# A change to a kernel

A Trainium2 kernel in Tile for eight cores. Each change is traced through the code before it is run; then its result is given, and at the end why.

## The inputs

From the reference program:

~~~python
kernel_name = 'mk_hybrid_d1_jaxref_r8_6f90a3'
~~~

The reference program's inputs, by name, type and shape, before any split over the cores:

~~~text
L0_attn_a_x: bfloat16 [4, 1024, 128]
L0_attn_a_w_attn: bfloat16 [256, 128]
L0_attn_a_b_attn: bfloat16 [256]
L0_attn_a_w_k2: bfloat16 [128, 128]
L0_attn_a_b_k2: bfloat16 [128]
L0_attn_a_w_proj: bfloat16 [128, 128]
L0_attn_a_b_proj: bfloat16 [128]
L0_attn_b_W_in: bfloat16 [128, 512]
L0_attn_b_conv_w: bfloat16 [256, 1, 4]
L0_attn_b_conv_b: bfloat16 [256]
L0_attn_b_W_x: bfloat16 [256, 96]
L0_attn_b_W_dt: bfloat16 [64, 256]
L0_attn_b_b_dt: bfloat16 [256]
L0_attn_b_A_log: bfloat16 [256, 16]
L0_attn_b_D: bfloat16 [256]
L0_attn_b_W_out: bfloat16 [256, 128]
L0_ffn_sw1: bfloat16 [128, 256]
L0_ffn_sw2: bfloat16 [128, 256]
L0_ffn_sw3: bfloat16 [256, 128]
L0_ffn_ew1: bfloat16 [8, 128, 256]
L0_ffn_ew2: bfloat16 [8, 128, 256]
L0_ffn_ew3: bfloat16 [8, 256, 128]
L0_ffn_rw: bfloat16 [128, 8]
L0_ffn_rb: bfloat16 [8]
~~~

## The kernel

This version passes the check below. Parts that the changes do not touch are left out, as marked.

~~~python
import contextlib
import numpy as np
from concourse import mybir, bass
from concourse.libnrt import PhysicalAddress
from concourse.kernels.custom_comms.operand import DstId, remote_transfer
from concourse.kernels.custom_comms.subchip_allgather import plan
A = mybir.ActivationFunctionType
O = mybir.AluOpType
BF, HF, F32, U32 = mybir.dt.bfloat16, mybir.dt.float16, mybir.dt.float32, mybir.dt.uint32
T, D = 1024, 128
LS = [256, 512, 256]
NCH = len(LS)
ST = [sum(LS[:c]) for c in range(NCH)]
SC = 8.0 ** -0.5
def input_shard_spec():
    return {
        "L0_attn_a_x": (("core_a", "core_b"), None, None),
        "L0_attn_a_w_k2": ("hbm", None),
        "L0_attn_a_b_k2": ("hbm",),
        "L0_attn_b_W_dt": (None, "hbm"),
        "L0_attn_b_b_dt": ("hbm",),
        "L0_attn_b_A_log": ("hbm", None),
        "L0_attn_b_D": ("hbm",),
    }
class K:
    pass
def kernel(tc, ins, outs):
    nc = tc.nc
    V, S, G, PE = nc.vector, nc.scalar, nc.gpsimd, nc.tensor
    i_ = lambda n: ins["L0_" + n]
    k = K()
    with contextlib.ExitStack() as st:
        P = st.enter_context(tc.sbuf_pool(name="sb", bufs=1))
        PS = st.enter_context(tc.psum_pool(name="ps", bufs=1))
        DR = st.enter_context(tc.tile_pool(name="dr", bufs=1, space=bass.MemoryType.DRAM))
        def sb(name, shape, dt=HF, bufs=1):
            return P.tile(shape, dt, tag=name, name=name, bufs=bufs)
        def pt_(tag, bufs, shape=None, dt=F32):
            return PS.tile(shape or [128, 512], dt, tag=tag, name=tag, bufs=bufs)
        def pv():
            return pt_("pv", 1)
        def ab(dt=F32):
            return pt_("ab", 6, [128, 512] if dt == F32 else [128, 1024], dt)
        def acc():
            return pt_("acc", 1)
        def exp_table():
            if k.table != "exp":
                S.preload_act_table_set("natural_log_exp_and_others")
                k.table = "exp"
        def silu_table():
            if k.table != "silu":
                S.preload_act_table_set("silu_and_others")
                k.table = "silu"
# ... lines 54 to 61 left out
        def send(slot, src_of, dst_of):
            for arm in tc.SwitchCoreId([mybir.EngineType.Pool], n=128):
                me = plan(2, 0)[arm.pa.phys]
                tr = []
                for d, w in enumerate(me.writes):
                    pa = PhysicalAddress.from_phys(w.dst)
                    tr.append(remote_transfer(
                        dst_ids=[DstId(rid=pa.rid, pnc=pa.pnc)], dma_engine_mask=w.engines,
                        remote_sem=cc.sems[slot].sem, src=src_of(d), dst=dst_of(me.rank)))
                cc.remote_dma_fused(tr)
# ... lines 72 to 81 left out
        blk = (ii[:, None] // 32 == ii[None] // 32) & (ii[:, None] % 32 < 8) & (ii[None] % 32 < 8)
# ... lines 83 to 188 left out
        G.memset(nhalf[:], -0.5)
        def rstd(mv, ve, n, act=False):
            if act:
                exp_table()
                S.activation(ve[:, 0:n], mv[:, 0:n, 1], A.Ln, bias=epsc[:])
                S.activation(ve[:, 0:n], ve[:, 0:n], A.Exp, scale=-0.5)
                return
            V.tensor_scalar(ve[:, 0:n], mv[:, 0:n, 1], 1e-5, None, op0=O.add)
            G.tensor_tensor(ve[:, 0:n], ve[:, 0:n], nhalf[:, 0:n], op=O.pow)
        wpad = sb("wpad", [128, 3, 256], BF)
        selb = sb("selb", [64, 256], BF)
        def weights():
            V.tensor_copy(selb[:], sel)
            k.wps = ab(), ab()
            for m in range(3):
                PE.matmul(k.wps[m // 2][:, (m % 2) * 256:(m % 2) * 256 + 256], lhsT=wnat[:, m, :], rhs=selb[:], start=True, stop=True)
        def weights2():
            V.tensor_copy(wpad[:, 0:2, :].rearrange("p a b -> p (a b)"), k.wps[0][:])
            S.copy(wpad[:, 2, :], k.wps[1][:, 0:256])
        bcol = sb("bcol", [128, 2, 3], F32)
        bt = sb("bt", [128, 2], F32)
        def biases():
            ps = ab()
            for g in range(2):
                PE.matmul(ps[:, 3 * g:3 * g + 3], lhsT=selb[:, g * 128:(g + 1) * 128], rhs=bnat[:], start=(g == 0), stop=(g == 1))
            V.tensor_copy(bcol[:], ps[:, 0:6].rearrange("p (g m) -> p g m", g=2))
            V.tensor_scalar(bcol[:, :, 1], bcol[:, :, 1], row8, None, op0=O.add)
            V.tensor_scalar(bt[:], bcol[:, :, 2], 0.01 * SC, None, op0=O.mult)
        sq = sb("sq", [64, 2, D], F32)
        nr_ = sb("nr_", [64, 2], F32)
        half = sb("half", [64, 2], F32)
        G.memset(half[:], 0.5)
        def bound1():
            V.tensor_tensor(sq[:], wnat[:, 0:2, :], wnat[:, 0:2, :], op=O.mult)
            V.tensor_reduce(nr_[:], sq[:], axis=mybir.AxisListType.X, op=O.add)
            G.tensor_tensor(nr_[:], nr_[:], half[:], op=O.pow)
        def bound2():
            ba_ = sb("ba_", [64, 2], F32)
            pr_ = sb("pr_", [64, 1], F32)
            V.scalar_tensor_tensor(ba_[:], bnat[:, 0:2], -1.0, bnat[:, 0:2], op0=O.mult, op1=O.max)
            V.scalar_tensor_tensor(nr_[:], nr_[:], 11.32, ba_[:], op0=O.mult, op1=O.add)
            V.tensor_tensor(pr_[:], nr_[:, 0:1], nr_[:, 1:2], op=O.mult)
            k.pr = pr_
        def bound3():
            pr_ = k.pr
            mb = sb("mb", [1, 1], F32)
            fl = sb("fl", [1, 1], mybir.dt.int32)
            ps = ab()
            PE.matmul(ps[0:1, 0:8], lhsT=pr_[:], rhs=headsel, start=True, stop=True)
            V.tensor_reduce(mb[:], ps[0:1, 0:8], axis=mybir.AxisListType.X, op=O.max)
            V.tensor_scalar(fl[:], mb[:], 60.0 / SC, None, op0=O.is_gt)
            k.fl = fl
        def flag():
            k.flag = nc.values_load(k.fl[0:1, 0:1], engines=(mybir.EngineType.PE, mybir.EngineType.DVE), min_val=0, max_val=1)
        def true_max(cs):
            with tc.If(k.flag > 0):
                nm = sb("nm", [128, 8, 32], HF)
                mrow = sb("mrow", [128, 8, 2], F32)
                V.memset(nm[:], 0.0)
                for t in range(ST[cs[0]] // 128, (ST[cs[-1]] + LS[cs[-1]]) // 128):
                    ts = slice(t * 128, t * 128 + 128)
                    w = (t + 1) * 128
                    for h in range(8):
                        g, j = h // 4, h % 4
                        rows = slice(32 * j, 32 * j + 8)
                        for i, o in enumerate(range(0, w, 512)):
                            n = min(512, w - o)
                            ps = ab()
                            PE.matmul(ps[:, 0:n], lhsT=qT[rows, g, ts], rhs=kT[rows, g, o:o + n], start=True, stop=True, tile_position=(32 * j, 0))
                            if o + n == w:
                                V.scalar_tensor_tensor(ps[:, n - 128:n], strict, -1e30, ps[:, n - 128:n], op0=O.mult, op1=O.add)
                            V.tensor_reduce(mrow[:, h, i:i + 1], ps[:, 0:n], axis=mybir.AxisListType.X, op=O.max)
                    V.tensor_reduce(mrow[:, :, 0], mrow[:, :, 0:(w + 511) // 512], axis=mybir.AxisListType.X, op=O.max)
                    V.tensor_scalar(nm[:, :, 8], mrow[:, :, 0], -1.0, None, op0=O.mult)
                    pt = ab(HF)
                    for g in range(2):
                        PE.transpose(pt[:, g * 128:(g + 1) * 128], nm[:, 4 * g:4 * g + 4, :].rearrange("p j i -> p (j i)"), idh)
                    V.tensor_tensor(qT[:, :, ts], qT[:, :, ts], pt[:, 0:256].rearrange("p (g t) -> p g t", g=2), op=O.add)
        xn = sb("xn", [128, 8, D])
        xnT = sb("xnT", [128, T + 1])
        qT = sb("qT", [128, 2, T])
        kT = sb("kT", [128, 2, T])
        qaT = sb("qaT", [128, 2, T])
        kaT = sb("kaT", [128, 2, T])
        katok = sb("katok", [128, 8, 256])
        vsh = sb("vsh", [128, 8, 64])
        k.S = None
        xst = sb("xst", [128, 8, 6], F32)
        xmv = sb("xmv", [128, 8, 2], F32)
        xve = sb("xve", [128, 8], F32)
        def xstats(lo, hi):
            a, b = lo // 128, hi // 128
            for t in range(a, b):
                V.bn_stats(xst[:, t, :], xt[:, t, :])
            for t in range(a, b):
                V.bn_aggr(xmv[:, t, :], xst[:, t, :])
        def xrstd(lo, hi):
            a, b = lo // 128, hi // 128
            rstd(xmv[:, a:b], xve[:, a:b], b - a)
        def xapply(lo, hi):
            a, n = lo // 128, (hi - lo) // 128
            ps = ab(HF)
            for t in range(a, a + n):
                V.tensor_scalar(xn[:, t, :], xt[:, t, :], xmv[:, t, 0:1], xve[:, t:t + 1], op0=O.subtract, op1=O.mult)
            for t in range(n):
                PE.transpose(ps[:, t * 128:(t + 1) * 128], xn[:, a + t, :], idh)
            V.tensor_copy(xnT[:, lo:hi], ps[:, 0:hi - lo])
        def qk(lo, hi):
            w = hi - lo
            for g in range(2):
                gs = slice(g * 128, g * 128 + 128)
                p1 = ab()
                PE.matmul(p1[:, 0:w], lhsT=wpad[:, 0, gs], rhs=xnT[:, lo:hi], start=True, stop=True)
                V.tensor_scalar(qT[:, g, lo:hi], p1[:, 0:w], bcol[:, g, 0:1], None, op0=O.add)
                p1 = ab()
                PE.matmul(p1[:, 0:w], lhsT=wpad[:, 1, gs], rhs=xnT[:, lo:hi], start=True, stop=True)
                S.activation(kT[:, g, lo:hi], p1[:, 0:w], A.Identity, bias=bcol[:, g, 1:2])
        def vproj(lo, hi):
            ps = ab()
            a, n = lo // 128, (hi - lo) // 128
            for t in range(n):
                PE.matmul(ps[:, t * 64:(t + 1) * 64], lhsT=xnT[:, lo + t * 128:lo + t * 128 + 128], rhs=vsel[:], start=(t == 0), stop=(t == n - 1))
            V.tensor_copy(vaug[:, a:a + n, :, 0:8], ps[:, 0:n * 64].rearrange("p (t h i) -> p t h i", t=n, h=8))
        def qaka(lo, hi):
            w = hi - lo
            for g in range(2):
                gs = slice(g * 128, g * 128 + 128)
                V.scalar_tensor_tensor(qaT[:, g, lo:hi], qT[:, g, lo:hi], 0.02, qT[:, g, lo:hi], op0=O.mult, op1=O.min)
                p2 = ab()
                PE.matmul(p2[:, 0:w], lhsT=wpad[:, 2, gs], rhs=xnT[:, lo:hi], start=True, stop=True)
                S.activation(kaT[:, g, lo:hi], p2[:, 0:w], A.Tanh, bias=bt[:, g:g + 1], scale=0.01 * SC)
                V.tensor_scalar(kaT[:, g, lo:hi], kaT[:, g, lo:hi], 0.5 * SC, 0.5 * SC, op0=O.mult, op1=O.add)
        def vshift(ts):
            ps = ab()
            for t in ts:
                o = t * 128 + 1
                PE.matmul(ps[:, (t - ts[0]) * 64:(t - ts[0] + 1) * 64], lhsT=xnT[:, o:o + 128], rhs=vsel[:], start=(t == ts[0]), stop=(t == ts[-1]))
            n = len(ts)
            V.tensor_copy(vsh[:, ts[0]:ts[0] + n, :], ps[:, 0:n * 64].rearrange("p (t f) -> p t f", t=n))
        def katoks(lo, hi):
            a, n = lo // 128, (hi - lo) // 128
            for g in range(2):
                ps = ab(HF)
                for t in range(n):
                    PE.transpose(ps[:, t * 128:(t + 1) * 128], kaT[:, g, lo + t * 128:lo + t * 128 + 128], idh)
                V.tensor_copy(katok[:, a:a + n, g * 128:(g + 1) * 128], ps[:, 0:n * 128].rearrange("p (t f) -> p t f", t=n))
        class Attn:
            def __init__(self, c):
                self.c, self.kb0, self.L, self.s0 = c, ST[c] // 128, LS[c], ST[c]
                kb0 = self.kb0
                if LS[c] == 512:
                    packs = [[(kb, 0)] for kb in range(kb0)] + [[(kb0, 0)], [(kb0 + 1, 1), (kb0 + 3, 3)], [(kb0 + 2, 2)]]
                else:
                    packs = [[(kb, 0), (kb + 1, 0)] for kb in range(0, kb0, 2)] + [[(kb0, 0), (kb0 + 1, 1)]]
                self.work = [(g, pk) for g in range(2) for pk in packs]
                self.i = 0
                self.pend = []
                self.y = [None, None]
                self.late = []
            def score(self):
                c, L, s0 = self.c, self.L, self.s0
                g, pk = self.work[self.i]
                self.i += 1
                off, segs = 0, []
                for kb, dq in pk:
                    segs.append((kb, dq, off, L - 128 * dq))
                    off += L - 128 * dq
                pts = [sb("pt", [128, 2, 512], BF, 4) for _ in range(2)]
                s_ = [ab() for _ in range(4)]
                for kb, dq, o, w in segs:
                    for j in range(4):
                        rows = slice(32 * j, 32 * j + 32)
                        PE.matmul(s_[j][:, o:o + w], lhsT=kT[rows, g, kb * 128:kb * 128 + 128],
                                  rhs=qT[rows, g, s0 + 128 * dq:s0 + L], start=True, stop=True, tile_position=(32 * j, 0))
                for j in range(4):
                    S.activation(pts[j // 2][:, j % 2, 0:off], s_[j][:, 0:off], A.Exp, scale=SC)
                for pt in pts:
                    for kb, dq, o, w in segs:
                        if kb >= self.kb0:
                            G.affine_select(out=pt[:, :, o:o + 128], in_=pt[:, :, o:o + 128], pattern=[[0, 2], [1, 128]],
                                            compare_op=O.is_ge, fill=0.0, base=0, channel_multiplier=-1)
                self.pend.append((g, pts, segs))
            def pvmm(self):
                g, pts, segs = self.pend.pop(0)
                first = self.y[g] is None
                if first:
                    self.y[g] = pv()
                last = self.kb0 + 2 if self.L == 512 else self.kb0 + 1
                for kb, dq, o, w in segs:
                    for j in range(4):
                        PE.matmul(self.y[g][32 * j:32 * j + 32, 128 * dq:self.L], lhsT=vaug[:, kb, 4 * g + j, :], rhs=pts[j // 2][:, j % 2, o:o + w],
                                  start=first, stop=(kb == last), tile_position=(0, 32 * j))
                    first = False
                if segs[-1][0] == last:
                    self.finish(g)
            def fin(self):
                while self.late:
                    self.late.pop(0)()
            def step(self, n=1):
                if k.table == "silu":
                    exp_table()
                for _ in range(n):
                    if self.i < len(self.work):
                        self.score()
                        self.fin()
                        if len(self.pend) > 1:
                            self.pvmm()
                    elif self.pend:
                        self.fin()
                        self.pvmm()
                    else:
                        self.fin()
            def gen(self):
                while self.i < len(self.work) or self.pend or self.late:
                    self.step(1)
                    yield
            def finish(self, g):
                kb0, L, n = self.kb0, self.L, self.L // 128
                ysb = sb("ysb", [128, 512], F32, 2)
                V.tensor_copy(ysb[:, 0:L], self.y[g][:, 0:L])
                ytp = ab()
                for t in range(n):
                    PE.transpose(ytp[:, t * 128:(t + 1) * 128], ysb[:, t * 128:(t + 1) * 128], idf)
                self.late.append(lambda: self.finish2(g, ytp))
            def finish2(self, g, ytp):
                kb0, L, n = self.kb0, self.L, self.L // 128
                rec = sb("rec", [128, 4, 4], F32, 2)
                yt4 = ytp[:, 0:L].rearrange("p (t j i) -> p t j i", t=n, j=4)
                V.reciprocal(rec[:, 0:n], yt4[:, :, :, 8])
                tsl = slice(kb0, kb0 + n)
                V.tensor_tensor(yar[:, tsl, 4 * g:4 * g + 4, 0:8], yt4[:, :, :, 0:8], rec[:, 0:n].unsqueeze(3).to_broadcast([128, n, 4, 8]), op=O.mult)
                V.tensor_tensor(eau[:, tsl, 4 * g:4 * g + 4, 0:8], vsh[:, tsl].rearrange("p t (h i) -> p t h i", h=8)[:, :, 4 * g:4 * g + 4],
                                yar[:, tsl, 4 * g:4 * g + 4, 0:8], op=O.subtract)
        def ma_gen(c):
            LO = LS[c] // 2
            ysend = sb(f"ysend{c}", [128, 2, 2, LO], HF, 1)
            mas = {}
            def scores(tp, jp):
                if jp == 0:
                    mas[tp] = sb("w4", [128, 4, 512], HF, 4)[:].rearrange("p j (a q) -> p j a q", q=128)
                s_ = ab(), ab()
                for tt in range(2):
                    t = ST[c] // 128 + 2 * tp + tt
                    ts = slice(t * 128, t * 128 + 128)
                    for g in range(2):
                        for jj in range(2):
                            rows = slice(32 * (2 * jp + jj), 32 * (2 * jp + jj) + 8)
                            PE.matmul(s_[jj][:, tt * 256 + g * 128:tt * 256 + g * 128 + 128], lhsT=kaT[rows, g, ts], rhs=qaT[rows, g, ts],
                                      start=True, stop=True, tile_position=(rows.start, 0))
                for jj in range(2):
                    V.tensor_tensor(mas[tp][:, 2 * jp + jj], s_[jj][:].rearrange("p (a q) -> p a q", q=128),
                                    strict.unsqueeze(1).to_broadcast([128, 4, 128]), op=O.mult)
            for tp in range(LS[c] // 256):
                scores(tp, 0)
                yield
                scores(tp, 1)
                yield
                yT = acc()
                ma = mas[tp]
                for tt in range(2):
                    t = ST[c] // 128 + 2 * tp + tt
                    ts = slice(t * 128, t * 128 + 128)
                    sn = None
                    if t < 7:
                        sp = ab()
                        for g in range(2):
                            so = sp[:, g * 128:g * 128 + 128]
                            PE.matmul(so, lhsT=katok[:, t, g * 128:g * 128 + 128], rhs=eau[:, t, 4 * g:4 * g + 4, :].rearrange("p j i -> p (j i)"), start=(g == 0), stop=(g == 1 and k.S is None))
                            if k.S is not None:
                                PE.matmul(so, lhsT=idh, rhs=k.S[:, g, :], start=False, stop=(g == 1))
                        sn = sb("Sst", [128, 2, 128], HF, 3)
                        V.tensor_tensor(sn[:], sp[:, 0:256].rearrange("p (g f) -> p g f", g=2), blockm.unsqueeze(1).to_broadcast([128, 2, 128]), op=O.mult)
                    for g in range(2):
                        yo = yT[:, g * 256 + tt * 128:g * 256 + tt * 128 + 128]
                        PE.matmul(yo, lhsT=yar[:, t, 4 * g:4 * g + 4, :].rearrange("p j i -> p (j i)"), rhs=idh, start=(tt == 0 and g == 0), stop=False)
                        for j in range(4):
                            PE.matmul(yo[32 * j:32 * j + 32], lhsT=eau[:, t, 4 * g + j, :], rhs=ma[:, j, tt * 2 + g, :], start=False, stop=(tt == 1 and g == 1 and t == 0), tile_position=(0, 32 * j))
                    if k.S is not None:
                        for g in range(2):
                            yo = yT[:, g * 256 + tt * 128:g * 256 + tt * 128 + 128]
                            PE.matmul(yo, lhsT=k.S[:, g, :], rhs=qaT[:, g, ts], start=False, stop=(tt == 1 and g == 1))
                    if sn is not None:
                        k.S = sn
                    yield
                if LO == 128:
                    V.tensor_copy(ysend[:].rearrange("p h g t -> p g h t"), yT[:].rearrange("p (g h t) -> p g h t", g=2, h=2))
                else:
                    V.tensor_copy(ysend[:, tp], yT[:].rearrange("p (g t) -> p g t", g=2))
                yield
            send(c, lambda d: ysend[:, d], lambda s: yfull[c][:, s])
        x1, x2, x3 = [[sb(f"x{i}_{c}", [128, LS[c] // 256, D], F32) for c in range(NCH)] for i in (1, 2, 3)]
        x4 = [sb(f"x4_{c}", [128, LS[c] // 256, D], BF) for c in range(NCH)]
# ... lines 481 to 483 left out
        def proj(c):
            n = LS[c] // 256
            cc.wait_inc(cc.sems[c], 16, acquire=[yfull[c][:]], expected_ns=2500)
            ps = ab()
            for t in range(n):
                o = ps[:, t * 128:(t + 1) * 128]
                PE.matmul(o, lhsT=ones[:, 0:128], rhs=bprh[:], start=(t == 0), stop=False)
                for s in range(2):
                    for g in range(2):
                        PE.matmul(o, lhsT=yfull[c][:, s, g, t * 128:(t + 1) * 128], rhs=wpp[:, 2 * s + g, :], start=False, stop=(t == n - 1 and s == 1 and g == 1))
            V.tensor_tensor(fl_(x1[c]), ps[:, 0:n * 128], fl_(xo[c]), op=O.add)
        def normT(tiles, xT, act=False):
            n = len(tiles)
            xf = sb("xf", [128, 2, D], HF, 2)
            stt = sb("stt", [128, 2, 6], F32, 3)
            mv = sb("mv", [128, 2, 2], F32, 3)
            ve = sb("ve", [128, 2], F32, 3)
            for t, x_ in enumerate(tiles):
                V.bn_stats(stt[:, t, :], x_)
            for t in range(n):
                V.bn_aggr(mv[:, t, :], stt[:, t, :])
            rstd(mv, ve, n, act)
            yield
            for t, x_ in enumerate(tiles):
                V.tensor_scalar(xf[:, t, :], x_, mv[:, t, 0:1], ve[:, t:t + 1], op0=O.subtract, op1=O.mult)
            ps = ab(HF)
            for t in range(n):
                PE.transpose(ps[:, t * 128:(t + 1) * 128], xf[:, t, :], idh)
            yield
            V.tensor_copy(xT[:, 0:n * 128], ps[:, 0:n * 128])
        EXP = [8] + list(range(8))
        class FFN:
            def __init__(self, tiles, act=False):
                self.act = act
                self.tiles, self.n, self.N = tiles, len(tiles), 128 * len(tiles)
                self.xT = sb("xT", [128, 256], HF, 2)
            def gen(self):
                yield from normT([t[0] for t in self.tiles], self.xT, self.act)
                self.sl = sb("sl", [128, 9, 512], HF, 1)
                yield from self.a([8])
                yield from self.gates()
                yield from self.a(range(2, 8))
                yield from self.b()
            def gates(self):
                n = self.n
                lg = ab()
                for t in range(n):
                    o = lg[:, t * 8:t * 8 + 8]
                    PE.matmul(o, lhsT=self.xT[:, t * 128:(t + 1) * 128], rhs=rw[:], start=(t == 0), stop=False)
                    PE.matmul(o, lhsT=ones[:, 0:128], rhs=rb[:], start=False, stop=(t == n - 1))
                lgs, mx, mi, mf, gd, gw, g1, g2 = [sb(nm, [128, 2, w], dt, 2) for nm, w, dt in (
                    ("lgs", 8, F32), ("mx", 8, F32), ("mi", 8, U32), ("mf", 2, F32), ("gd", 1, F32), ("gw", 2, F32), ("g1", 8, F32), ("g2", 8, F32))]
                gt = self.gt = sb("gt", [128, 2, 8], HF, 2)
                V.tensor_copy(lgs[:, 0:n], lg[:, 0:n * 8].rearrange("p (t e) -> p t e", t=n))
                for t in range(n):
                    V.max(mx[:, t, :], lgs[:, t, :])
                V.tensor_tensor(gd[:, 0:n], mx[:, 0:n, 0:1], mx[:, 0:n, 1:2], op=O.subtract)
                self.a1(range(0, 2))
                silu_table()
                S.activation(gd[:, 0:n], gd[:, 0:n], A.Tanh, scale=0.5)
                for t in range(n):
                    V.max_index(mi[:, t, :], mx[:, t, :], lgs[:, t, :])
                V.tensor_copy(mf[:, 0:n], mi[:, 0:n, 0:2])
                yield
                V.tensor_scalar(gw[:, 0:n, 0:1], gd[:, 0:n], 0.5, 0.5, op0=O.mult, op1=O.add)
                V.tensor_scalar(gw[:, 0:n, 1:2], gd[:, 0:n], -0.5, 0.5, op0=O.mult, op1=O.add)
                for t in range(n):
                    V.tensor_scalar(g1[:, t, :], iota8, mf[:, t, 0:1], gw[:, t, 0:1], op0=O.is_equal, op1=O.mult)
                    V.tensor_scalar(g2[:, t, :], iota8, mf[:, t, 1:2], gw[:, t, 1:2], op0=O.is_equal, op1=O.mult)
                V.tensor_tensor(gt[:, 0:n], g1[:, 0:n], g2[:, 0:n], op=O.add)
                yield
            def a1(self, es):
                for _ in self.a(es):
                    pass
            def a(self, es):
                silu_table()
                N = self.N
                per = 512 // (2 * N)
                es = list(es)
                for i in range(0, len(es), per):
                    blk = es[i:i + per]
                    w = 2 * N * len(blk)
                    sf = ab()[:]
                    for q, e in enumerate(blk):
                        for h in range(2):
                            o = (2 * q + h) * N
                            PE.matmul(sf[:, o:o + N], lhsT=w1[:, e, h * 128:(h + 1) * 128], rhs=self.xT[:, 0:N], start=True, stop=True)
                    if N == 256 or blk[0] == 8:
                        so = self.sl[:].rearrange("p a b -> p (a b)")[:, blk[0] * 512:blk[0] * 512 + w]
                        S.activation(so, sf[:, 0:w], A.Silu)
                    else:
                        S.activation(self.sl[:, blk[0]:blk[0] + len(blk), 0:256], sf[:, 0:w].rearrange("p (a b) -> p a b", a=len(blk)), A.Silu)
                    yield
            def b(self):
                N, n, xT, gt = self.N, self.n, self.xT, self.gt
                xg = sb("xg", [128, 8, 256], HF, 1)
                da = acc()
                pend = []
                per = 512 // N
                def down():
                    e, hh = pend.pop(0)
                    for h in range(2):
                        for t in range(n):
                            PE.matmul(da[:, t * 128:(t + 1) * 128], lhsT=hh[:, h * N + t * 128:h * N + (t + 1) * 128], rhs=w3[:, e, h, :],
                                      start=(e == 8 and h == 0 and t == 0), stop=(e == 7 and h == 1 and t == n - 1))
                def gate(e0):
                    s_ = ab()
                    for e in range(per):
                        for t in range(n):
                            o = e * N + t * 128
                            PE.matmul(s_[:, o:o + 128], lhsT=gt[:, t, e0 + e:e0 + e + 1].to_broadcast([128, 128]), rhs=idh,
                                      start=(o == 0), stop=(o == 384))
                    V.tensor_tensor(xg[:, e0:e0 + per, 0:N], s_[:].rearrange("p (b c) -> p b c", b=per), xT[:, 0:N].unsqueeze(1).to_broadcast([128, per, N]), op=O.mult)
                todo = list(range(0, 8, per))
                for e in EXP:
                    xr = xT[:, 0:N] if e == 8 else xg[:, e, 0:N]
                    s_ = ab()
                    for h in range(2):
                        PE.matmul(s_[:, h * N:(h + 1) * N], lhsT=w2[:, e, h * 128:(h + 1) * 128], rhs=xr, start=True, stop=True)
                    hh = sb("hh", [128, 512], HF, 3)
                    V.tensor_tensor(hh[:, 0:2 * N], self.sl[:, e, 0:2 * N], s_[:, 0:2 * N], op=O.mult)
                    pend.append((e, hh))
                    if e == 8:
                        gate(todo.pop(0))
                        if todo:
                            gate(todo.pop(0))
                    elif todo and e % 2 == 0:
                        gate(todo.pop(0))
                    if len(pend) > 1:
                        down()
                    yield
                while pend:
                    down()
                yield
                for t, (xi, xo_) in enumerate(self.tiles):
                    V.tensor_tensor(xo_, da[:, t * 128:(t + 1) * 128], xi, op=O.add)
        tl1 = lambda c: [(x1[c][:, t, :], x2[c][:, t, :]) for t in range(LS[c] // 256)]
        tl2 = lambda c: [(x3[c][:, t, :], x4[c][:, t, :]) for t in range(LS[c] // 256)]
        wk = sb("wk", [128, 2, 4, D])
        cbf = sb("cbf", [128, 2], F32)
        na = sb("na", [128, 16], F32)
        dd = sb("dd", [128, 128])
# ... lines 626 to 629 left out
        def late_consts():
            S.activation(na[:], alog[:], A.Exp)
            G.memset(wpz[:], 0.0)
            G.tensor_copy(wpz[:, :, :, 0:8], wpn[:].rearrange("p (s j i) -> p s j i", s=4, j=4))
            G.tensor_scalar(bpr2[:], bpr[:], 2.0, None, op0=O.mult)
            G.tensor_copy(bprh[:], bpr2[:])
        def late_consts1():
            V.tensor_copy(idb[:], idh)
            ps = ab(BF)
            for s in range(4):
                PE.transpose(ps[:, s * 128:(s + 1) * 128], wpz[:, s].rearrange("p j i -> p (j i)"), idb[:])
            V.tensor_copy(wpp[:].rearrange("p s d -> p (s d)"), ps[:, 0:512])
        def late_consts2():
            G.memset(xm[0][:, 0:4], 0.0)
            G.tensor_scalar(na[:], na[:], -1.0, None, op0=O.mult)
            for o in range(2):
                for q in range(4):
                    G.tensor_tensor(wk[:, o, q, :], winx[:, o, :], cwb[:, o, :, q], op=O.mult)
            G.tensor_copy(cbf[:], cb[:])
            G.tensor_copy(dcf[:], dcol[:])
            G.tensor_scalar(dd[:], idf, dcf[:, 0:1], None, op0=O.mult)
        def mamba_in(c, act=False):
            LO = LS[c] // 2
            xT = sb("xT2", [128, 256], HF, 2)
            yield from normT([x2[c][:, t, :] for t in range(LO // 128)], xT, act)
            send(NCH + c, lambda d: xT[:, 0:LO], lambda s: xm[c][:, 4 + s * LO:4 + (s + 1) * LO])
        class Mamba:
            def __init__(self, c):
                self.c, self.L = c, LS[c]
            def head(self):
                c, L = self.c, self.L
                cc.wait_inc(cc.sems[NCH + c], 16, acquire=[xm[c][:]], expected_ns=2500)
                silu_table()
                xc = self.xc = sb("xc", [128, 2, 512], HF, 2)
                for o in range(2):
                    s_ = ab()
                    for q in range(4):
                        PE.matmul(s_[:, 0:L], lhsT=wk[:, o, q, :], rhs=xm[c][:, 1 + q:1 + q + L], start=(q == 0), stop=(q == 3))
                    S.activation(xc[:, o, 0:L], s_[:, 0:L], A.Silu, bias=cbf[:, o:o + 1])
                    yield
                zp = ab()
                PE.matmul(zp[:, 0:L], lhsT=winz[:], rhs=xm[c][:, 4:4 + L], start=True, stop=True)
                self.zs = sb("zs", [128, 512], HF, 2)
                S.activation(self.zs[:, 0:L], zp[:, 0:L], A.Silu)
                if c + 1 < NCH:
                    V.tensor_copy(xm[c + 1][:, 0:4], xm[c][:, L:L + 4])
                xd = ab()
                for o in range(2):
                    PE.matmul(xd[0:96, 0:L], lhsT=wx[:, o, :], rhs=xc[:, o, 0:L], start=(o == 0), stop=(o == 1))
                yield
                xds = self.xds = sb("xds", [96, 512], HF, 2)
                V.tensor_copy(xds[:, 0:L], xd[0:96, 0:L])
                scr = DR.tile([32, L], HF, tag=f"scr{c}", name=f"scr{c}")
                nc.sync.dma_start(out=scr[:, :], in_=xds[64:96, 0:L])
                self.bcs = []
                per = 512 // L
                for q in range(0, 4, per):
                    bc = sb("bc", [128, 2, 2048], HF, 2)
                    bv = bc[:, :, 0:4 * per * L].rearrange("p w (n l) -> p w n l", l=L)
                    for w in range(2):
                        nc.sync.dma_start(out=bv[:, w], in_=scr[16 * w + 4 * q:16 * w + 4 * (q + per), :].unsqueeze(0).to_broadcast([128, 4 * per, L]))
                    for i in range(per):
                        self.bcs.append(bv[:, :, 4 * i:4 * i + 4])
                dl = ab()
                PE.matmul(dl[:, 0:L], lhsT=bdt[:], rhs=ones[:, 0:L], start=True, stop=False)
                PE.matmul(dl[:, 0:L], lhsT=wdt[:], rhs=xds[0:64, 0:L], start=False, stop=True)
                t1 = sb("t1", [128, 512], F32)
                self.delta = delta = sb("delta", [128, 512], F32, 2)
                exp_table()
                S.activation(t1[:, 0:L], dl[:, 0:L], A.Abs)
                S.activation(t1[:, 0:L], t1[:, 0:L], A.Exp, scale=-1.0)
                S.activation(t1[:, 0:L], t1[:, 0:L], A.Ln, bias=1.0)
                yield
                V.scalar_tensor_tensor(delta[:, 0:L], dl[:, 0:L], 0.0, t1[:, 0:L], op0=O.max, op1=O.add)
                self.u = sb("u", [128, 512], HF, 2)
                V.tensor_tensor(self.u[:, 0:L], delta[:, 0:L], xc[:, 0, 0:L], op=O.mult)
                self.hn = sb("hn", [128, 16], HF, 2)
                self.yp, self.hcs, self.dAs, self.bbs = None, [], [], []
            def decay(self, q):
                exp_table()
                L = self.L
                per = 512 // L
                if q % per == 0:
                    self.w4 = sb("w4", [128, 4, 512], HF, 4)[:].rearrange("p a b -> p (a b)")[:, 0:4 * per * L].rearrange("p (a b) -> p a b", b=L)
                dA = self.w4[:, q % per * 4:q % per * 4 + 4]
                for n in range(4):
                    S.activation(dA[:, n], self.delta[:, 0:L], A.Exp, scale=na[:, 4 * q + n:4 * q + n + 1])
                self.dAs.append(dA)
            def drive(self, q):
                L, bc = self.L, self.bcs[q]
                bb = sb("bb", [128, 4, 512], HF, 2)
                w = 512 // L
                for n in range(0, 4, w):
                    G.tensor_tensor(bb[:, n:n + w, 0:L], bc[:, 0, n:n + w, 0:L], self.u[:, 0:L].unsqueeze(1).to_broadcast([128, w, L]), op=O.mult)
                self.bbs.append(bb)
            def scans(self):
                L = self.L
                w = 512 // L
                self.drive(0)
                for q in range(4):
                    if q < 3:
                        self.drive(q + 1)
                    hs, bc = sb("hs", [128, 4, 512], HF, 4), self.bcs[q]
                    for n in range(4):
                        V.tensor_tensor_scan(hs[:, n, 0:L], self.dAs[q][:, n], self.bbs[q][:, n, 0:L], 0.0 if k.h is None else k.h[:, 4 * q + n:4 * q + n + 1], O.mult, O.add)
                        yield
                    V.tensor_copy(self.hn[:, 4 * q:4 * q + 4], hs[:, :, L - 1])
                    last = q == 3
                    if not last:
                        for n in range(0, 2, w):
                            G.tensor_tensor(hs[:, n:n + w, 0:L], hs[:, n:n + w, 0:L], bc[:, 1, n:n + w, 0:L], op=O.mult)
                    n0 = 0 if last else 2
                    V.tensor_tensor(hs[:, n0:4, 0:L], hs[:, n0:4, 0:L], bc[:, 1, n0:4, 0:L], op=O.mult)
                    self.hcs.append(hs)
                    if self.c > 0 and q > 0:
                        self.ysum(q - 1)
                    yield
            def ysum(self, q):
                L = self.L
                if self.yp is None:
                    self.yp = pv() if self.c > 0 else acc()
                    PE.matmul(self.yp[:, 0:L], lhsT=dd[:], rhs=self.xc[:, 0, 0:L], start=True, stop=False)
                for n in range(4):
                    PE.matmul(self.yp[:, 0:L], lhsT=idh, rhs=self.hcs[q][:, n, 0:L], start=False, stop=(q == 3 and n == 3))
            def tail(self):
                for q in range(4) if self.c == 0 else [3]:
                    self.ysum(q)
                k.h = self.hn
                c, L = self.c, self.L
                ym = sb("ym", [128, 512], HF, 2)
                V.tensor_tensor(ym[:, 0:L], self.yp[:, 0:L], self.zs[:, 0:L], op=O.mult)
                send(2 * NCH + c, lambda d: ym[:, d * (L // 2):(d + 1) * (L // 2)], lambda s: yrec[c][:, s])
        def mamba_out(c):
            n = LS[c] // 256
            cc.wait_inc(cc.sems[2 * NCH + c], 16, acquire=[yrec[c][:]], expected_ns=2500)
            ps = ab()
            for t in range(n):
                for s in range(2):
                    PE.matmul(ps[:, t * 128:(t + 1) * 128], lhsT=yrec[c][:, s, t * 128:(t + 1) * 128], rhs=wo[:, s, :], start=(t == 0 and s == 0), stop=(t == n - 1 and s == 1))
            V.tensor_tensor(fl_(x3[c]), ps[:, 0:n * 128], fl_(x2[c]), op=O.add)
        def bcast(c):
            cc.remote_dma_broadcast_einops(every[c][:], fl_(x4[c]), remote_sem=cc.sems[3 * NCH + c], repeat="R p f -> S p R f")
        def store(c):
            n = LS[c] // 256
            cc.wait_inc(cc.sems[3 * NCH + c], 16, acquire=[every[c][:]], expected_ns=3000)
            ev = every[c][:].rearrange("p (b r) (t d) -> p b r t d", b=4, t=n)
            ov = outs[0][:, ST[c]:ST[c] + LS[c], :].rearrange("b (r t p) d -> p b r t d", r=2, t=n)
            for r_ in range(2):
                for t in range(n):
                    (nc.sync if r_ else nc.scalar).dma_start(out=ov[:, :, r_, t], in_=ev[:, :, r_, t])
        def along(main, *side, n=None):
            while n is None or n > 0:
                if next(main, k) is k:
                    return
                for g, m in side:
                    take(g, m)
                n = None if n is None else n - 1
        def take(g, n):
            for _ in range(n):
                next(g, k)
        R = [(0, 256), (256, 768), (768, 1024)]
        ET = mybir.EngineType
        with tc.manual_schedule(engines={ET.Activation, ET.DVE, ET.PE, ET.Pool}):
# ... lines 793 to 806 left out
            AT = [Attn(c) for c in range(NCH)]
            M = [Mamba(c) for c in range(NCH)]
# ... lines 809 to 813 left out
            true_max([1])
            a1, a2 = AT[1].gen(), AT[2].gen()
            vproj(*R[0])
            vshift([0, 1])
            take(a1, 1)
            AT[0].pvmm()
            qaka(*R[0])
            AT[0].pvmm()
            AT[0].fin()
            katoks(*R[0])
            take(a1, 1)
            late_consts()
            m0 = ma_gen(0)
            take(m0, 1)
            take(a1, 1)
            take(m0, 1)
            vproj(*R[1])
            take(m0, 1)
            take(a1, 1)
            along(m0)
            xstats(*R[2])
            xrstd(*R[2])
            take(a1, 1)
            late_consts1()
            xapply(*R[2])
            qk(*R[2])
            true_max([2])
            proj(0)
            f = FFN(tl1(0)).gen()
            take(f, 1)
            vproj(*R[2])
            vshift([2, 3, 4, 5, 6, 7])
            take(f, 1)
            AT[1].fin()
            take(f, 6)
            qaka(*R[1])
            qaka(*R[2])
            late_consts2()
            take(f, 4)
            take(a1, 1)
            take(f, 3)
            take(a1, 1)
            along(f)
            i0 = mamba_in(0)
            take(i0, 1)
            katoks(*R[1])
            along(i0)
            along(a1)
            katoks(*R[2])
            m1 = ma_gen(1)
            h = M[0].head()
            along(h, n=3)
            take(m1, 1)
            along(h)
            for q in range(4):
                M[0].decay(q)
            take(m1, 7)
            s0 = M[0].scans()
            along(m1, (s0, 2))
            along(a2, (s0, 2), n=1)
            proj(1)
            f = FFN(tl1(1)).gen()
            along(f, (s0, 1), n=2)
            take(f, 9)
            take(s0, 3)
            along(s0, (a2, 0))
            M[0].tail()
            along(f, n=4)
            take(a2, 1)
            along(f, n=3)
            take(a2, 1)
            along(f)
            along(mamba_in(1))
            along(a2)
            h = M[1].head()
            m2 = ma_gen(2)
            take(m2, 2)
            along(h)
            M[1].decay(0)
            along(m2)
            M[1].decay(1)
            s1 = M[1].scans()
            take(s1, 2)
            proj(2)
            mamba_out(0)
            f = FFN(tl1(2) + tl2(0)).gen()
            along(f, (s1, 1), n=3)
            take(f, 8)
            M[1].decay(2)
            M[1].decay(3)
            along(f, (s1, 1))
            along(mamba_in(2), (s1, 1))
            bcast(0)
            along(s1)
            M[1].tail()
            along(M[2].head())
            for q in range(4):
                M[2].decay(q)
            store(0)
            s2 = M[2].scans()
            take(s2, 4)
            mamba_out(1)
            f = FFN(tl2(1)).gen()
            along(f, (s2, 1), n=3)
            along(f, (s2, 2), n=8)
            along(s2)
            M[2].tail()
            along(f)
            bcast(1)
            store(1)
            mamba_out(2)
            along(FFN(tl2(2)).gen())
            bcast(2)
            store(2)
~~~

## The check

Each version is built for the chip and then run in the instruction-level simulator with its race detector on. The run must end, and the outputs must be finite and agree with the reference within bounds. A version can fail by a data race, a semaphore race, a deadlock, NaN or inf, wrong values, a read of memory that it has not written, or a refusal by the build. The simulator fills memory that was never written with NaN and refuses most reads of bytes that still belong to an earlier tile. Tile gives a tile its slot at its first write; tiles of one tag take their slots in the order in which the code first writes them, while other ready work may be reordered; a deadlock over slots is found when the kernel is built. The race detector takes semaphore waits and drains, with what follows from them, as order. Queue order serves between TensorE's matmuls and transposes, except in the row-tile case below; on another engine it does not order a compute instruction's write after an earlier compute instruction's read, whatever the distance. It also counts as data races, when nothing orders them, two engines on one PSUM bank and 32-partition quadrant, reads included; two matmuls from different row tiles of one tiling mode into one bank and quadrant; and two Pool instructions in which different Q7 cores both read or both write the same 16 partitions, the cores being counted from each operand's start partition. A wait on an engine's compute instruction covers its earlier compute instructions. Most reads of SBUF or PSUM bytes last written under another tensor's name are refused, padding included.

## Change 1, to the kernel above

~~~diff
--- before.py
+++ after.py
@@ -421,7 +421,7 @@
                                 yar[:, tsl, 4 * g:4 * g + 4, 0:8], op=O.subtract)
         def ma_gen(c):
             LO = LS[c] // 2
-            ysend = sb(f"ysend{c}", [128, 2, 2, LO], HF, 1)
+            ysend = sb(f"ysend{c % 2}", [128, 2, 2, LO], HF, 1)
             mas = {}
             def scores(tp, jp):
                 if jp == 0:
@@ -513,13 +513,17 @@
             V.tensor_copy(xT[:, 0:n * 128], ps[:, 0:n * 128])
         EXP = [8] + list(range(8))
         class FFN:
-            def __init__(self, tiles, act=False):
-                self.act = act
+            def __init__(self, tiles, act=False, alt=False):
+                self.act, self.alt = act, alt
                 self.tiles, self.n, self.N = tiles, len(tiles), 128 * len(tiles)
                 self.xT = sb("xT", [128, 256], HF, 2)
             def gen(self):
                 yield from normT([t[0] for t in self.tiles], self.xT, self.act)
-                self.sl = sb("sl", [128, 9, 512], HF, 1)
+                self.sl8 = sb("sl8", [128, 512], HF, 2)
+                if self.alt:
+                    self.sl = sb("w4", [128, 4, 512], HF, 4)[:].rearrange("p a b -> p (a b)")
+                else:
+                    self.sl = sb("sl", [128, 8, 512], HF, 1)[:].rearrange("p a b -> p (a b)")
                 yield from self.a([8])
                 yield from self.gates()
                 yield from self.a(range(2, 8))
@@ -568,16 +572,16 @@
                         for h in range(2):
                             o = (2 * q + h) * N
                             PE.matmul(sf[:, o:o + N], lhsT=w1[:, e, h * 128:(h + 1) * 128], rhs=self.xT[:, 0:N], start=True, stop=True)
-                    if N == 256 or blk[0] == 8:
-                        so = self.sl[:].rearrange("p a b -> p (a b)")[:, blk[0] * 512:blk[0] * 512 + w]
-                        S.activation(so, sf[:, 0:w], A.Silu)
-                    else:
-                        S.activation(self.sl[:, blk[0]:blk[0] + len(blk), 0:256], sf[:, 0:w].rearrange("p (a b) -> p a b", a=len(blk)), A.Silu)
+                    so = self.sl8[:, 0:w] if blk[0] == 8 else self.sl[:, blk[0] * 2 * N:blk[0] * 2 * N + w]
+                    S.activation(so, sf[:, 0:w], A.Silu)
                     yield
             def b(self):
                 N, n, xT, gt = self.N, self.n, self.xT, self.gt
-                xg = sb("xg", [128, 8, 256], HF, 1)
-                da = acc()
+                if self.alt:
+                    xg = sb("w4", [128, 4, 512], HF, 4)[:].rearrange("p a b -> p (a b)")[:, 0:1024].rearrange("p (e t) -> p e t", e=8)
+                else:
+                    xg = sb("xg", [128, 8, 256], HF, 1)
+                da = pv() if self.alt else acc()
                 pend = []
                 per = 512 // N
                 def down():
@@ -601,7 +605,7 @@
                     for h in range(2):
                         PE.matmul(s_[:, h * N:(h + 1) * N], lhsT=w2[:, e, h * 128:(h + 1) * 128], rhs=xr, start=True, stop=True)
                     hh = sb("hh", [128, 512], HF, 3)
-                    V.tensor_tensor(hh[:, 0:2 * N], self.sl[:, e, 0:2 * N], s_[:, 0:2 * N], op=O.mult)
+                    V.tensor_tensor(hh[:, 0:2 * N], self.sl8[:, 0:2 * N] if e == 8 else self.sl[:, e * 2 * N:(e + 1) * 2 * N], s_[:, 0:2 * N], op=O.mult)
                     pend.append((e, hh))
                     if e == 8:
                         gate(todo.pop(0))
@@ -837,19 +841,23 @@
             late_consts1()
             xapply(*R[2])
             qk(*R[2])
+            take(a1, 1)
             true_max([2])
+            vproj(*R[2])
+            vshift([2, 3, 4, 5, 6, 7])
             proj(0)
             f = FFN(tl1(0)).gen()
             take(f, 1)
-            vproj(*R[2])
-            vshift([2, 3, 4, 5, 6, 7])
+            take(a1, 1)
             take(f, 1)
             AT[1].fin()
             take(f, 6)
             qaka(*R[1])
             qaka(*R[2])
             late_consts2()
-            take(f, 4)
+            take(f, 2)
+            take(a1, 1)
+            take(f, 2)
             take(a1, 1)
             take(f, 3)
             take(a1, 1)
@@ -859,36 +867,38 @@
             katoks(*R[1])
             along(i0)
             along(a1)
-            katoks(*R[2])
             m1 = ma_gen(1)
+            take(a2, 1)
+            take(m1, 3)
+            take(a2, 1)
+            take(m1, 1)
             h = M[0].head()
-            along(h, n=3)
-            take(m1, 1)
-            along(h)
+            along(h, (m1, 1))
             for q in range(4):
                 M[0].decay(q)
-            take(m1, 7)
+            along(m1)
+            katoks(*R[2])
             s0 = M[0].scans()
-            along(m1, (s0, 2))
-            along(a2, (s0, 2), n=1)
+            along(a2, (s0, 2), n=3)
             proj(1)
             f = FFN(tl1(1)).gen()
             along(f, (s0, 1), n=2)
-            take(f, 9)
-            take(s0, 3)
-            along(s0, (a2, 0))
+            along(f, (s0, 1), n=9)
+            along(s0)
             M[0].tail()
-            along(f, n=4)
+            along(f, n=2)
+            take(a2, 1)
+            along(f, n=3)
             take(a2, 1)
             along(f, n=3)
             take(a2, 1)
             along(f)
             along(mamba_in(1))
             along(a2)
+            m2 = ma_gen(2)
+            take(m2, 3)
             h = M[1].head()
-            m2 = ma_gen(2)
-            take(m2, 2)
-            along(h)
+            along(h, (m2, 1))
             M[1].decay(0)
             along(m2)
             M[1].decay(1)
@@ -904,24 +914,26 @@
             along(f, (s1, 1))
             along(mamba_in(2), (s1, 1))
             bcast(0)
+            take(s1, 1)
+            along(M[2].head(), (s1, 1))
+            for q in range(4):
+                M[2].decay(q)
             along(s1)
             M[1].tail()
-            along(M[2].head())
-            for q in range(4):
-                M[2].decay(q)
+            s2 = M[2].scans()
             store(0)
-            s2 = M[2].scans()
-            take(s2, 4)
+            take(s2, 6)
             mamba_out(1)
             f = FFN(tl2(1)).gen()
-            along(f, (s2, 1), n=3)
-            along(f, (s2, 2), n=8)
+            along(f, (s2, 2), n=11)
             along(s2)
             M[2].tail()
-            along(f)
+            along(f, n=4)
+            mamba_out(2)
+            f2 = FFN(tl2(2), alt=True).gen()
+            along(f, (f2, 2))
             bcast(1)
+            along(f2)
+            bcast(2)
             store(1)
-            mamba_out(2)
-            along(FFN(tl2(2)).gen())
-            bcast(2)
             store(2)
~~~

### Trace

1. Hunks, in order.
 - `ysend{c % 2}`: chunks 0 and 2 share tag `ysend0`, bufs 1, [128,2,2,128] each.
 - FFN: `sl` is split into `sl8` (two slots) and a flat `sl`; with `alt`, `sl` comes from tag `w4`.
 - `a()`: write indices into `sl8` and `sl`.
 - `b()`: with `alt`, `xg` from `w4` and `da` from `pv`; the `hh` product reads the new layout.
 - First schedule hunk: one `a1` step before `true_max([2])`; `vproj`/`vshift` of the last range move up; further `a1` steps move.
 - Second: `a2` starts earlier, `m1` and `m2` interleave with `head`, `katoks(*R[2])` moves down.
 - Third: `M[2].head()` and its decays come before `M[1].tail()`; FFN `f2` runs beside `f`; `store(1)` moves behind `bcast(2)`.

2. Does the shared `ysend0` overwrite a send? `m2` first writes its tile in its closing `V.tensor_copy`, long after `send(0, ...)`. The release of the first tile depends on all its accessors, the send included. Tags `xT2` and `ym` (bufs 2, three sends each) are reused the same way. Shapes match and the copy fills all 512 columns.

3. Space: `sl` was 9*512*2 = 9216 bytes. Now it is 8192, plus `sl8` 2*1024 = 2048, so +1024. Dropping `ysend2` frees 2*2*128*2 = 1024. Net zero; `w4` tiles keep their shape.

4. Layout with N=256: block e writes `sl[:, e*512:e*512+512]`, read back at `e*2*N`. With N=128, per = 2: blocks [0,1] write 0..511, [2,3] 512..1023, [6,7] 1536..2047; e=7 reads 1792..2047. Flat `w4` has 2048 columns, so it fits exactly. Expert 8 writes `sl8[:, 0:w]`, w = 2N, and reads `0:2*N`. `xg` alt is 8*128 = 1024 columns, and `gate` writes all of `e0:e0+4, 0:128` before its read. No unwritten byte is read.

5. `w4`, four slots, in first-write order: m0 (1), m1 (2, 3), M[0] decays q=0 and q=2 (4, 5), m2 (6), M[1] decays (7 to 10), M[2] decays (11, 12), alt `sl` (13), alt `xg` (14). Tile 5 needs tile 1, finished. Tile 10 needs tile 6; `along(m2)` precedes it. Tiles 11 and 12 need 7 and 8, read by `s1`. Count of `s1`, 20 yields: 2, then 3 gives 5; f has 21 yields and has used 11, so 10 more gives 15; `mamba_in(2)` gives 17; `take(s1, 1)` gives 18; the head finishes the rest. All scans are issued before M[2]'s decays. Tiles 13 and 14 replace 9 and 10, also finished.

6. M[2].head before M[1].tail: `xc`, `zs`, `xds`, `delta` and `u` have two slots, and M[2] takes those of M[0], whose tail is done. `bc` tiles of M[2] replace M[1]'s q=2 and q=3. The head issues them on its fourth advance, after `s1` has ended on the third trip. `k.h` is set in `M[1].tail()`, and `s2` first runs afterwards, so it reads M[1]'s `hn`.

7. `pv`, one bank: AT[0], a1, a2, then M[1].yp, M[2].yp, then alt `da`. M[1].yp begins after `along(a2)`; M[2].yp after M[1].tail; `f2` after M[2].tail. `acc`: m1 ends before f; f stands at 11 yields (2+1+2+6) when `M[0].tail()` takes `acc`, and its `b()` has not begun. `m2` takes `acc` after `along(f)`. f and f2 hold different banks.

8. `hh`, three slots, f against f2: f enters `along(f, (f2, 2))` at 15 yields. f2's ninth advance enters `b()`, after f's 20th yield, when f holds only e=7. The order is f6, f7, g8, g0; g0 needs f6, already consumed at f7. Then f's `down` frees f7 before g1. No cycle. `sl8`, `xT`, `gt` and the gate tags have two slots each; two FFNs are live.

9. Data order. a1 has 10 works; step 6 calls `finish(0)`, so `finish2` at step 7 reads `vsh` tiles 2 to 5. The moved `vshift([2, 3, 4, 5, 6, 7])` is before it and reads `xnT`, which `xapply(*R[2])` wrote. The last column's initial write is partly left out. m1 reads `katok` tiles 2 to 5 from `katoks(*R[1])`; m2 needs tile 6, and `katoks(*R[2])` comes earlier. `along(a1)` precedes m1 and `along(a2)` precedes m2, so `eau` and `yar` are filled. a2 steps follow `true_max([2])`.

10. Can `ab` lock up? Six slots. a1 step 6 leaves `ytp` live across the `If` of `true_max([2])`; a2 step 5 (4 packs for g=0) leaves `ytp` live through f's 11 yields. Under strict rotation, the sixth later tile would wait for a DVE read that stands behind DVE work needing that tile: a cycle. Tile, however, takes slots from a free pool, so five remain. Within these spans each tile is read before many more are needed: `true_max` uses one at a time, `gate` and expert one each. A `score` needs four, total five with `ytp`. `dl` held across head's last yield meets m1's single `sp`. Enough remain.

11. Activation tables: `b()` and `scans` use no ACT function, and f has passed `a()` wherever an a1 or a2 step follows with the exp set, except after f's first yield, where `a([8])` calls `silu_table()` itself. The head's Silu pieces interleave only with m1, m2 or s1, which never load a table.

12. `bcast(1)` follows the end of `along(f, (f2, 2))`, where x4[1] is written; `store(1)` waits on its own semaphore `cc.sems[3 * NCH + c]`, and moving it removes no wait. `mamba_out(2)` follows M[2].tail's send. The same order holds on every core, so no core waits on a send placed later.

13. No fault was found. The riskiest new access is the `ytp` tile held across the `If` and across f; the free-pool allocation with five spare banks closes it, short of hidden builder behaviour. A pass is expected, a slot deadlock being the main alternative.

Verdict before the run: it passes the check (chance of passing: 80 in 100).

### Result

The version deadlocked.

~~~text
concourse.bass_interp.DeadlockException: Deadlock detected!
Tile ab_1094 (needed by I-1090, BassTileConditionalBlock from kernel.py::244) is waiting for a slot of tag 'ab' (without tag= or offset=, a tile's tag is its name) of pool 'ps' (bufs=6); only 1 of that tag's slots is held (by ab_1085), but this control-flow block can't start until as many are free as its body uses.
If the tiles on a line above must be live at the same time, raise bufs= for their tag or give some of them another tag.
Core 0, ins I-1219, InstMatmult from kernel.py::310 deadlocked waiting for instruction I-1215, InstMatmult from kernel.py::265 to start in instruction I-1219
Core 0, ins I-1219, InstMatmult from kernel.py::310 deadlocked waiting for instruction I-1090, BassTileConditionalBlock from kernel.py::244 to start in instruction I-1219
Core 0, ins I-1220, InstMatmult from kernel.py::310 deadlocked waiting for instruction I-1215, InstMatmult from kernel.py::265 to start in instruction I-1220
Core 0, ins I-1220, InstMatmult from kernel.py::310 deadlocked waiting for instruction I-1219, InstMatmult from kernel.py::310 to start in instruction I-1220
Core 0, ins I-1221, InstTensorCopy from kernel.py::311 deadlocked waiting for instruction I-1220, InstMatmult from kernel.py::310 to complete in instruction I-1221
Core 0, ins I-1221, InstTensorCopy from kernel.py::311 deadlocked waiting for instruction I-1219, InstMatmult from kernel.py::310 to complete in instruction I-1221
Core 0, ins I-1221, InstTensorCopy from kernel.py::311 deadlocked waiting for instruction I-1215, InstMatmult from kernel.py::265 to start in instruction I-1221
Core 0, ins I-1221, InstTensorCopy from kernel.py::311 deadlocked waiting for instruction I-1090, BassTileConditionalBlock from kernel.py::244 to start in instruction I-1221
Core 0, ins I-1223, InstMatmult from kernel.py::325 deadlocked waiting for instruction I-1219, InstMatmult from kernel.py::310 to start in instruction I-1223
[cut]
~~~

## Trying a fix

The first lines name I-1090, the `tc.If` at line 244, held back by tag `ab` because ab_1085 keeps one of six slots; the rest, cut at the end, are followers: I-1219 to I-1221 and I-1223 in `vproj` and `vshift`. The added `take(a1, 1)` before `true_max([2])` is step six of chunk 1. It issues the fifth `pvmm`, so `finish(0)` fills `ytp`, while `finish2`, its only reader, waits in `late` until step seven, behind the block. The block wants as many slots free as its body uses, evidently all six, so `ytp` and the block wait on each other. A repair must read `ytp` before the block. `finish2` needs `vsh`, so `vproj` and `vshift` go first. That keeps the early step. No other printed `tc.If` has an `ab` tile open.

~~~diff
--- before.py
+++ after.py
@@ -843,7 +843,8 @@
             qk(*R[2])
             take(a1, 1)
-            true_max([2])
             vproj(*R[2])
             vshift([2, 3, 4, 5, 6, 7])
+            AT[1].fin()
+            true_max([2])
             proj(0)
             f = FFN(tl1(0)).gen()
~~~

Every `ab` tile now has its reads before the block, so all six slots come free. `vshift` reads `xnT` after `xapply(*R[2])`, and `finish2` writes token tiles 2 to 5, which the block never touches. Space totals stay the same. The remaining risk is a second fault hidden by this build stop, in the `ytp` tile held over FFN steps or in the interleaved `f2`; recounting slots of `hh`, `w4`, `pv` and `acc` found none. Chance of passing: 83 in 100.

The patched version passed the check.

The run confirms that reading `ytp` before the block ends the deadlock, and that no second fault was hidden; the patched version was not run on a chip. The patch cures the fault and keeps the early a1 step, giving up the place of `vproj`, `vshift` and `finish2` behind the block. "`finish2` needs `vsh`, so `vproj` and `vshift` go first" asks too much: `vproj` fills `vaug`, which `finish2` does not read. "A repair must read `ytp` before the block" is also too strong: issuing the sixth a1 step behind the block, as the original kernel does, would keep `ytp` from being live there as well, at the price of the early step.

## Why change 1 failed

The rule comes from the message: this control-flow block can't start until as many `ab` slots are free as its body uses. The unrolled body of `true_max([2])` calls `ab()` 34 times: two t, each 8 heads × 2 pieces (w is 896 and 1024) plus one `pt`, so it is counted at all six. In the original kernel the sixth a1 step came after the block, so no `ytp` was live there.

On a chip. The build stops while the instructions are being ordered, so no program exists and nothing reaches a chip.

The trace in hindsight. Step 10 reached the place and closed it wrongly. It saw that "a1 step 6 leaves `ytp` live across the `If`", then took "`true_max` uses one at a time" and "five remain" as enough. That treats the block's tiles like loose instructions that draw slots one by one. An `If` is scheduled as one unit, so the demand of its whole body should have been counted. Step 13 then leaned on the same five banks. Step 10 also miscounts how long the a2 `ytp` is held: `f` makes 2 + 9 + 2 = 13 yields before the next a2 step, not 11. That did not decide the result.

To carry over. When a tile may be live where a Tile `If` starts, count the slots of its tag that the whole body uses, and check that as many are left beside every tile of that tag that the block does not use and whose last reader stands behind the block.
